# A change to a kernel

A Trainium2 kernel in raw Bass. Each change is traced through the code before it is run; then its result is given, and at the end why.

## The inputs

The reference program's inputs, by name, type and shape:

~~~text
x: float32 [3327, 256]
adj: int32 [3327, 3327]
L0_gnn_W: float32 [256, 256]
L0_gnn_r: float32 [512, 1]
L0_ffn_gate_w: float32 [256, 8]
L0_ffn_gate_b: float32 [8]
L0_ffn_W1: float32 [8, 256, 512]
L0_ffn_b1: float32 [8, 512]
L0_ffn_W2: float32 [8, 512, 256]
L0_ffn_b2: float32 [8, 256]
L1_gnn_weight: float32 [256, 256]
L1_gnn_weight_u: float32 [4, 64, 1]
L1_gnn_weight_v: float32 [4, 64, 1]
L1_gnn_bias: float32 [1, 256]
L1_gnn_proj_w: float32 [256, 256]
L1_gnn_proj_b: float32 [256]
L1_ffn_Wr: float32 [256, 8]
L1_ffn_br: float32 [8]
L1_ffn_ln_g: float32 [8, 256]
L1_ffn_ln_b: float32 [8, 256]
L1_ffn_W1: float32 [8, 256, 1024]
L1_ffn_b1: float32 [8, 1024]
L1_ffn_W2: float32 [8, 1024, 256]
L1_ffn_b2: float32 [8, 256]
~~~

## The kernel

This version passes the check below. Parts that the changes do not touch are left out, as marked.

~~~python
from contextlib import ExitStack
import concourse.bass as bass
from concourse import mybir
ALU = mybir.AluOpType
ACT = mybir.ActivationFunctionType
F32 = mybir.dt.float32
BF16 = mybir.dt.bfloat16
U8 = mybir.dt.uint8
I8 = mybir.dt.int8
U32 = mybir.dt.uint32
F8 = mybir.dt.float8e4
F8W = mybir.dt.float8e5
I32 = mybir.dt.int32
AXX = mybir.AxisListType.X
P = 128
NODES = 3327
T = 26
# ... lines 18 to 36 left out
IDLE_PRODUCTS = 32
IN_VALUES = 6
SIDES = (0, 12, T)
GROUPS = ((0, 12), (12, 21), (21, T))
# ... lines 41 to 44 left out
        self.H = heads
        self.HD = D // heads
        self.B = bins
        self.W = width
        self.NQ = 3 if heads > 1 else 2
        self.blocks = NP // width
        self.tail = NP - self.blocks * width
# ... lines 52 to 54 left out
def program(nc, x_in, adjT, w0T, w0, r0, w1, w1T, uv1, proj_wT, bias1, proj_b1,
# ... lines 56 to 58 left out
    with ctx:
        def sb(name, shape, dt=F32):
            return ctx.enter_context(nc.sbuf_tensor(name, shape, dt))
        def sem(name):
            held.append(nc.alloc_semaphore(name=name))
            return held[-1]
# ... lines 65 to 70 left out
        bank = [ctx.enter_context(nc.psum_tensor(f"bank{i}", [P, 512], F32)) for i in range(8)]
        X = sb("X", [P, T * D])
        arena = sb("arena", [P, ARENA])
        def words(start, n):
            return arena[:, start:start + n]
        mask = words(MASK_AT, MASK_WORDS).bitcast(U8)
        V = words(V_AT, T * VW)
        ident = sb("ident", [P, P])
        zeros = sb("zeros", [P, 512], BF16)
# ... lines 80 to 92 left out
        q_cols = sb("q_cols", [P, 3 * 4 * T])
# ... lines 94 to 123 left out
        def constants_gpsimd(pool):
            pool.memset(ident[:, :], 0.0).then_inc(id_zero, 1)
# ... lines 126 to 128 left out
            pool.memset(zeros[:, :], 0.0).then_inc(const_ready, 1)
# ... lines 130 to 172 left out
        class Attention:
            def __init__(self, L, tag):
# ... lines 175 to 201 left out
                self.ones_row = words(k, P)
# ... lines 203 to 207 left out
                self.qt = words(k, L.NQ * P)
# ... lines 209 to 213 left out
                RW = L.NQ * H * L.W
                self.rows = [words(k + r * RW, RW) for r in range(2)]
                k += 2 * RW
                self.slots = 2 if H > 1 else self.RING
                self.prob = [words(k + s * H * L.W, H * L.W) for s in range(self.slots)]
                k += self.slots * H * L.W
                if H > 1:
                    self.live = [words(k + s * H * L.W // 4, H * L.W // 4).bitcast(U8) for s in range(2)]
# ... lines 222 to 227 stand in the diff
                assert k <= ARENA, (tag, k)
                self.nt = L.W // P
# ... lines 230 to 259 left out
                self.bin_steps = sem(tag + "bin_steps")
                self.edge_ready = sem(tag + "edge_ready")
# ... lines 262 to 267 stand in the diff
                self.exps = sem(tag + "exps")
                self.qt_ready = sem(tag + "qt_ready")
                self.qt_copied = sem(tag + "qt_copied")
# ... lines 271 to 274 left out
                self.rows_loaded = [sem(f"{tag}rows_loaded{s}") for s in range(2)]
# ... lines 276 to 310 left out
            def values_sync(self, sp):
                wc = self.w_cols
                mats = [(w0T, w0, r0), (w1, w1T, uv1)][self.L.H > 1]
# ... lines 314 to 325 left out
            def values_vector(self, v):
                L, H = self.L, self.L.H
                v.memset(self.ones_row[:, :], 1.0).then_inc(self.reach_best, 1)
# ... lines 329 to 376 left out
            def values_scalar(self, a):
                layer_norm_sqrt(a, self)
                with a.Fori(0, PAIRS) as i:
                    for s in range(2):
                        a.wait_ge(self.tp_ready[s], i + 1 + 1)
                        a.wait_ge(self.vp_ready[s], i + 1)
                        a.copy(self.xt[s], bank[s][:, 0:D]).then_inc(self.xt_ready[s], 1)
# ... lines 384 to 464 left out
            def far_vector(self, v):
                H = self.L.H
                st = self.far_steps
                v.tensor_reduce(far[:, :], reach_all[:, 0:2 * H], AXX, ALU.max).then_inc(st, 1)
                v.tensor_tensor(edges[:, 0:H], reach_all[:, 0:H], reach_all[:, H:2 * H], ALU.add).then_inc(st, 1)
                v.wait_ge(st, 2)
                v.tensor_reduce(edges[:, H:H + 1], edges[:, 0:H], AXX, ALU.max).then_inc(st, 1)
                v.wait_ge(st, 3)
                v.scalar_tensor_tensor(out=far[:, :], in0=edges[:, H:H + 1], scalar=QUICK_REACH / QUICK_SPAN,
                                       in1=far[:, :], op0=ALU.mult, op1=ALU.max).then_inc(st, 1)
                v.wait_ge(st, 4)
                v.tensor_scalar(is_far[:, :], far[:, :], QUICK_REACH, None, ALU.is_ge)
            def own_row_tensor(self, pe):
                HT = self.L.H * T
                for s in range(2):
                    pe.wait_ge(self.vp_free[s], PAIRS + 1)
                pe.transpose(bank[0][0:HT, 0:P], s_all[:, HT:2 * HT], ident[:, :]).then_inc(self.own_turned, 1)
            def own_row_scalar(self, a):
                HT = self.L.H * T
                a.wait_ge(self.own_turned, 1)
                a.copy(self.own, bank[0][0:HT, 0:P]).then_inc(self.own_copied, 1)
            def own_row_sync(self, sp):
                HT = self.L.H * T
# ... lines 488 to 490 left out
            def reach_tensor(self, pe):
                H2 = 2 * self.L.H
                pe.wait_ge(self.reach_part, 2)
                pe.transpose(bank[7][0:H2, 0:P], reach[:, 0:H2], ident[:, :]).then_inc(self.reach_turned, 1)
# ... lines 495 to 537 left out
            def rows_vector(self, v):
                L, H, B = self.L, self.L.H, self.L.B
                HB, HT = H * B, H * T
# ... lines 541 to 560 left out
                v.tensor_tensor(m, si, m, ALU.add).then_inc(self.m_steps, 1)
                v.wait_ge(self.m_steps, 1)
                v.scalar_tensor_tensor(out=found[:, 0:HT], in0=m, scalar=SLOPE, in1=m, op0=ALU.mult, op1=ALU.max
                                       ).then_inc(self.m_steps, 1)
                v.wait_ge(self.m_steps, 2)
                v.tensor_tensor(q_cols[:, 0:HT], si, found[:, 0:HT], ALU.subtract).then_inc(self.m_steps, 1)
                v.scalar_tensor_tensor(out=q_cols[:, HT:2 * HT], in0=si, scalar=SLOPE, in1=found[:, 0:HT],
                                       op0=ALU.mult, op1=ALU.subtract).then_inc(self.m_steps, 1)
                for q in range(2):
                    v.wait_ge(self.qt_ready, q + 1)
                    last = v.tensor_copy(self.qt[0:HT, q * P:(q + 1) * P], bank[q][0:HT, 0:P]
                                         ).then_inc(self.qt_copied, 1)
            def rows_scalar(self, a):
                HT = self.L.H * T
                a.activation(d_all[:, 0:HT], s_all[:, 0:HT], ACT.Exp, scale=SLOPE)
                a.wait_ge(self.m_steps, 4)
                a.activation(q_cols[:, HT:2 * HT], q_cols[:, HT:2 * HT], ACT.Exp).then_inc(self.exps, 1)
            def rows_tensor(self, pe):
                HT = self.L.H * T
                pe.wait_ge(self.exps, 1)
                pe.wait_ge(self.cpos_done, 1)
                for q in range(2):
                    pe.transpose(bank[q][0:HT, 0:P], q_cols[:, q * HT:(q + 1) * HT], ident[:, :]
                                 ).then_inc(self.qt_ready, 1)
            def rows_sync(self, sp):
                HT = self.L.H * T
                sp.wait_ge(self.qt_copied, 2)
                sp.dma_start(qd[0:2 * HT, :].rearrange("(q r) p -> r q p", r=HT),
                             self.qt[0:HT, 0:2 * P].rearrange("r (q p) -> r q p", p=P)).then_inc(self.q_stored, 16)
                sp.wait_ge(self.q_stored, 16)
            def group_columns(self, g):
                t0, t1 = GROUPS[g]
                if g == 0:
                    return [bank[5 + (t - t0) // 8][:, at((t - t0) % 8 * 64, 64)] for t in range(t0, t1)]
                return [bank[3 + (t - t0) // 3][:, at(D + 1 + (t - t0) % 3 * 64, 64)] for t in range(t0, t1)]
            def group_count(self, pe, g, c):
                t0 = GROUPS[g][0]
                for n, col in enumerate(self.group_columns(g)):
                    a = c * NP + (t0 + n) * P
# ... lines 600 to 603 left out
            def first_count_tensor(self, pe):
                pe.wait_ge(self.edge_ready, 1)
                for b in (5, 6):
                    pe.matmul(bank[b][:, :], zeros[:, 0:P], zeros[:, :], start=True, stop=True)
# ... lines 608 to 611 left out
                    last = self.group_count(pe, 0, c)
                last.then_inc(self.counted, 1)
# ... lines 614 to 621 stand in the diff
                per = 8 if g == 0 else 3
                first = 5 if g == 0 else 3
# ... lines 624 to 629 left out
            def group_rows(self, v, g):
                t0, t1 = GROUPS[g]
                n, B = t1 - t0, self.L.B
                v.wait_ge(self.cpos_done, self.CPOS[g])
                f, m, si = found[:, t0:t1], m_row[:, t0:t1], s_all[:, T + t0:T + t1]
# ... lines 635 to 639 left out
                v.tensor_tensor(m, si, m, ALU.add).then_inc(self.m_steps, 1)
                v.wait_ge(self.m_steps, 4 * g + 1)
                v.scalar_tensor_tensor(out=f, in0=m, scalar=SLOPE, in1=m, op0=ALU.mult, op1=ALU.max
                                       ).then_inc(self.m_steps, 1)
                v.wait_ge(self.m_steps, 4 * g + 2)
                v.tensor_tensor(q_cols[:, t0:t1], si, f, ALU.subtract).then_inc(self.m_steps, 1)
                v.scalar_tensor_tensor(out=q_cols[:, T + t0:T + t1], in0=si, scalar=SLOPE, in1=f,
                                       op0=ALU.mult, op1=ALU.subtract).then_inc(self.m_steps, 1)
            def first_rows_vector(self, v):
                for k in range(IN_VALUES, PAIRS):
                    first_shift(v, k)
                v.wait_ge(self.counted, 1)
# ... lines 652 to 659 stand in the diff
                a.activation(q_cols[:, T + t0:T + t1], q_cols[:, T + t0:T + t1], ACT.Exp).then_inc(self.exps, 1)
            def first_rows_scalar(self, a):
# ... lines 662 to 667 stand in the diff
                    sp.wait_ge(self.qt_copied, 1)
                    sp.dma_start(qd[0:2 * T, :].rearrange("(q r) p -> r q p", r=T)[t0:t1],
                                 self.qt[0:t1 - t0, 0:2 * P].rearrange("r (q p) -> r q p", p=P)
# ... lines 671 to 673 left out
                sp.wait_ge(self.exps, g + 1)
                for q in range(2):
                    sp.dma_start(qd[q * T + t0:q * T + t1, :].rearrange("t p -> p t"),
                                 q_cols[:, q * T + t0:q * T + t1], allow_slow_non_contiguous=True
                                 ).then_inc(self.q_stored, 16)
                sp.wait_ge(self.q_stored, 16 + 32 * g)
            def single_sync(self, sp):
# ... lines 681 to 687 stand in the diff
                    if b == 7:
                        self.group_sync(sp, 2)
                    sp.wait_ge(self.rows_free[r], b // 2 + 1)
                    sp.dma_start(self.rows[r].rearrange("p (q w) -> p q w", w=L.W)[:, :, 0:w],
                                 q_all[:, b * L.W:b * L.W + w].partition_broadcast(P)).then_inc(self.rows_loaded[r], 16)
            def each_block(self, eng, body):
                with eng.Fori(0, self.L.blocks // 2) as bp:
                    for r in range(2):
                        body(2 * bp + r, bp, r, self.nt)
                body(self.L.blocks, self.L.blocks // 2, 0, self.L.tail // P)
            def attend_sync(self, sp):
                L = self.L
                q_all = qd[0:L.NQ * L.H * T, :].rearrange("(r t) p -> r (t p)", t=T)
                def body(b, bp, r, nt):
                    sp.wait_ge(self.rows_free[r], bp + 1)
                    w = nt * P
                    sp.dma_start(self.rows[r].rearrange("p (q w) -> p q w", w=L.W)[:, :, 0:w],
                                 q_all[:, at(b * L.W, w)].partition_broadcast(P)).then_inc(self.rows_loaded[r], 16)
                self.each_block(sp, body)
            def attend_scalar(self, a):
                L, H = self.L, self.L.H
                def body(b, bp, r, nt):
                    a.wait_ge(self.rows_loaded[r], 16 * (bp + 1))
                    with a.Fori(0, PAIRS) as i:
                        for s in range(2):
                            for h in range(H):
                                a.wait_ge(self.exp_used[h], b * T + 2 * i + s + 1)
                                a.activation(self.exp_bank[h][:, 0:nt * P], self.rows[r][:, h * L.W:h * L.W + nt * P],
# ... lines 716 to 718 left out
            def attend_vector(self, v):
                L, H, W = self.L, self.L.H, self.L.W
                def body(b, bp, r, nt):
                    w = nt * P
                    rows = self.rows[r]
                    with v.Fori(0, PAIRS) as i:
                        for s in range(2):
                            c = 2 * i + s
                            v.wait_ge(self.prob_used[s], b * PAIRS + i + 1)
                            for h in range(H):
                                v.wait_ge(self.exp_ready[h], b * T + c + 1)
                                v.scalar_tensor_tensor(
                                    out=self.prob[s][:, h * W:h * W + w], in0=rows[:, (H + h) * W:(H + h) * W + w],
                                    scalar=d_all[:, at(h * T + c, 1)], in1=self.exp_bank[h][:, 0:w],
                                    op0=ALU.mult, op1=ALU.max).then_inc(self.exp_used[h], 1)
                                v.scalar_tensor_tensor(
                                    out=self.live[s][:, h * W:h * W + w],
                                    in0=rows[:, (2 * H + h) * W:(2 * H + h) * W + w],
                                    scalar=neg_sj[:, at(h * T + c, 1)], in1=mask[:, at(c * NP + b * W, w)],
# ... lines 738 to 740 left out
                            pv = self.prob[s].rearrange("p (h w) -> p h w", w=W)[:, :, 0:w]
                            v.tensor_tensor(pv, pv, self.live[s].rearrange("p (h w) -> p h w", w=W)[:, :, 0:w],
# ... lines 743 to 767 left out
            def attend_tensor(self, pe):
                L, H, W = self.L, self.L.H, self.L.W
                cols = H * (L.HD + 1)
                def body(b, bp, r, nt):
                    pe.wait_ge(self.acc_free, b + 1)
                    for n in range(nt):
                        pe.matmul(bank[n][:, 0:cols], zeros[:, 0:P], zeros[:, 0:cols], start=True, stop=True)
                    with pe.Fori(0, PAIRS) as i:
                        for s in range(2):
                            c = 2 * i + s
                            pe.wait_ge(self.prob_ready[s], b * PAIRS + i + 1)
                            for n in range(nt):
                                for h in range(H):
                                    hw = L.HD + 1
                                    last = pe.matmul(bank[n][:, h * hw:(h + 1) * hw],
                                                     self.prob[s][:, h * W + n * P:h * W + (n + 1) * P],
# ... lines 784 to 787 left out
            RING = 8
            def each_chunk(self, eng, body):
                R = self.RING
                with eng.Fori(0, T // R) as i:
# ... lines 792 to 799 left out
                    o = self.attn_out[:, i * 2 * D:(i + 1) * 2 * D]
                    a.activation(o, o, ACT.Gelu).then_inc(self.out_ready, 1)
# ... lines 802 to 808 stand in the diff
                        a.activation(self.exp_bank[s][:, 0:nt * P], self.rows[r][:, 0:nt * P], ACT.Exp,
                                     bias=s_all[:, at(c, 1)]).then_inc(self.exp_ready[s], 1)
# ... lines 811 to 828 left out
                block_of(8, self.L.tail // P)
# ... lines 830 to 833 left out
            def single_vector(self, v, stat):
                L, W, nt_, R = self.L, self.L.W, self.nt, self.RING
                assert L.blocks == 8 and T == 3 * R + 2
                def larger(b, nt, c, q, i):
# ... lines 838 to 840 left out
                    v.scalar_tensor_tensor(out=self.prob[q][:, 0:w], in0=self.rows[r][:, W:W + w],
                                           scalar=d_all[:, at(c, 1)], in1=self.exp_bank[s][:, 0:w],
                                           op0=ALU.mult, op1=ALU.max).then_inc(self.exp_used[s], 1)
                def masked(b, nt, c, q, i):
                    w, s, used = nt * P, q % 2, b * PAIRS + R // 2 * i + q // 2
                    v.wait_ge(self.exp_used[s], used + 2)
                    v.tensor_tensor(self.prob[q][:, 0:w], self.prob[q][:, 0:w], mask[:, at(c * NP + b * W, w)],
# ... lines 848 to 872 left out
                def block_of(b, nt):
# ... lines 874 to 895 left out
                    with v.Fori(1, n) as i:
# ... lines 897 to 908 left out
                for b in range(L.blocks):
                    block_of(b, nt_)
                block_of(L.blocks, L.tail // P)
# ... lines 912 to 915 left out
                normalise(L.blocks, L.tail // P)
                add_pairs(12, PAIRS)
                stats_of(12, PAIRS)
            def single_tensor(self, pe):
                L = self.L
                def block_of(b, nt):
# ... lines 922 to 925 left out
                    for n in range(nt):
                        pe.matmul(bank[3 * r + n][:, 0:w], zeros[:, 0:P], zeros[:, 0:w], start=True, stop=True)
# ... lines 928 to 942 left out
                    pe.matmul(bank[3 * r][:, 0:64], zeros[:, 0:P], zeros[:, 0:64], start=False, stop=False,
                              skip_group_check=True).then_inc(self.acc_done[r], 1)
                for b in range(L.blocks):
# ... lines 946 to 952 stand in the diff
                    sp.wait_ge(self.x_added, i + 1)
                    sp.dma_start(xd[at(i * 2 * P, 2 * P), :].rearrange("(t p) d -> p t d", p=P),
# ... lines 955 to 957 left out
        class Signed:
            W = 512
            NT = W // P
            BLOCKS = NP // W
            STEP = 4
            STEPS = T // STEP
            HC = 65
            KW = 3 * HC
            def __init__(self, A, tag):
                self.A, self.H = A, A.L.H
                assert self.BLOCKS == 6 and NP - 6 * self.W == self.W // 2 and T == 4 * self.STEPS + 2
                k = WORK_AT
                pw = T * 2 * self.KW // 2
                self.parts = [words(k + s * pw, pw).bitcast(BF16) for s in range(2)]
                k += 2 * pw
# ... lines 973 to 979 stand in the diff
                    self.split.append([words(k, size), words(k + size, size)])
                    k += 2 * size
# ... lines 982 to 984 left out
                self.sums = words(k, self.NT * 2 * self.HC)
                k += self.NT * 2 * self.HC
# ... lines 987 to 990 left out
                self.row_steps = sem(tag + "row_steps")
                self.scale_steps = sem(tag + "scale_steps")
# ... lines 993 to 999 stand in the diff
                self.split_used = [sem(f"{tag}split_used{s}") for s in range(3)]
                self.bank_free = [sem(f"{tag}bank_free{r}") for r in range(2)]
                self.fold_steps = sem(tag + "fold_steps")
                self.waited = {e: sem(tag + "waited_" + e) for e in ("a", "dve", "pe")}
                start_at_one.extend(self.row_used + [self.pos_ready, self.parts_ready] + self.neg_ready + self.split_used + self.bank_free)
            def each_block(self, eng, body):
                with eng.Fori(0, self.BLOCKS // 2) as j:
                    for r in range(2):
                        body(j, r, self.NT)
                body(self.BLOCKS // 2, 0, self.NT // 2)
            def row_sync(self, sp):
                H = self.H
                flat = qd.rearrange("r p -> (r p)")
                with sp.Fori(0, H) as h:
                    def body(j, r, nt):
                        sp.wait_ge(self.row_used[r], h * (4 - r) + j + 1)
                        sp.dma_start(self.row[r][:, 0:nt * P],
                                     flat[at(((2 * H + h) * T) * P + (2 * j + r) * self.W, nt * P)]
                                     .partition_broadcast(P)).then_inc(self.row_loaded[r], 16)
                    self.each_block(sp, body)
            def sign_scalar(self, a):
                H, W = self.H, self.W
# ... lines 1022 to 1024 left out
                a.activation(q_cols[:, 0:2 * H * T], q_cols[:, 0:2 * H * T], ACT.Exp).then_inc(self.exp_ready, 1)
                a.activation(self.steep_sj, s_all[:, 0:H * T], ACT.Copy, scale=STEEP).then_inc(self.steep_ready, 1)
                a.wait_ge(self.steep_ready, 1)
                for h in range(H):
                    def body(j, r, nt, h=h):
# ... lines 1030 to 1040 stand in the diff
                                                    self.row[r][:, 0:nt * P], ACT.Sigmoid, scale=STEEP,
                                                    bias=self.steep_sj[:, h * T + c + q:h * T + c + q + 1],
                                                    saturate=False)
                            last.then_inc(self.sign_ready[slot], 1)
# ... lines 1045 to 1052 stand in the diff
                c0 = group * self.STEP
                f = self.scaled.rearrange("p (k c x) -> p k c x", k=2, c=self.STEP)[:, :, 0:chunks, :]
                out_ = self.parts[h % 2][:, at(c0 * 2 * self.KW, chunks * 2 * self.KW)].rearrange(
                    "p (c k g x) -> p k c g x", c=chunks, k=2, g=3)
                return c0, h * 7 + group, f, out_
            def part_scale(self, v, h, group, chunks):
# ... lines 1059 to 1062 left out
                for kind, e in enumerate((self.exp_sj, d_all)):
                    last = v.tensor_tensor(f[:, kind, :, :], vals,
# ... lines 1065 to 1067 left out
            def part_round(self, v, h, group, chunks, g):
                _, nth, f, out_ = self.part_views(h, group, chunks)
                v.wait_ge(self.scale_steps, nth * 4 + 2 * g + 1)
                v.tensor_copy(out_[:, :, :, g, :], f).then_inc(self.scale_steps, 1)
            def part_rest(self, v, h, group, chunks):
                _, nth, f, out_ = self.part_views(h, group, chunks)
                v.wait_ge(self.scale_steps, nth * 4 + 2)
                v.tensor_tensor(f, f, out_[:, :, :, 0, :], ALU.subtract).then_inc(self.scale_steps, 1)
            def part_low(self, v, h, group, chunks):
                _, nth, f, out_ = self.part_views(h, group, chunks)
# ... lines 1078 to 1086 left out
            def split_vector(self, v):
                H, W, NT, HC = self.H, self.W, self.NT, self.HC
                HT, st = H * T, self.row_steps
                si, top, low = s_all[:, HT:2 * HT], m_row[:, 0:HT], found[:, 0:HT]
                for h in range(H):
                    v.tensor_scalar(top[:, h * T:(h + 1) * T], si[:, h * T:(h + 1) * T], reach_all[:, h:h + 1], None,
                                    ALU.add).then_inc(st, 1)
                v.wait_ge(st, H)
                v.scalar_tensor_tensor(out=low, in0=top, scalar=SLOPE, in1=top, op0=ALU.mult, op1=ALU.max
                                       ).then_inc(st, 1)
                v.wait_ge(st, H + 1)
                v.tensor_tensor(q_cols[:, 0:HT], si, low, ALU.subtract).then_inc(st, 1)
                v.scalar_tensor_tensor(out=q_cols[:, HT:2 * HT], in0=si, scalar=SLOPE, in1=low, op0=ALU.mult,
                                       op1=ALU.subtract).then_inc(st, 1)
# ... lines 1101 to 1104 left out
                def step(b, k, c, chunks, nt, sslot, sn, slot, n_slot, nth):
                    w = nt * P // 4
                    def ring(t):
                        return t.bitcast(U32).rearrange("p (q w) -> p q w", w=W // 4)[:, 0:chunks, 0:w]
                    m = m32[:, at(c * NW, chunks * NW)].rearrange("p (q w) -> p q w", w=NW)[:, :, at(k * (W // 4), w)]
                    sg = ring(self.sign[sslot])
                    pos, neg = (ring(t) for t in self.split[slot])
                    v.wait_ge(self.sign_ready[sslot], sn + 1)
                    v.wait_ge(self.split_used[slot], n_slot + 1)
                    v.scalar_tensor_tensor(out=pos, in0=sg, scalar=1, in1=m, op0=ALU.logical_shift_left,
                                           op1=ALU.bitwise_and).then_inc(self.pos_ready, 1)
                    v.scalar_tensor_tensor(out=neg, in0=sg, scalar=0x08080808, in1=m, op0=ALU.bitwise_xor,
                                           op1=ALU.bitwise_and).then_inc(self.neg_ready[slot], 1)
# ... lines 1118 to 1120 left out
                def fold_sum(first, last, h, k, j, r, nt):
                    if first == 0:
                        v.wait_ge(self.split_used[2], h * 7 + k + 2)
                    for n in range(first, min(last, nt)):
                        done = v.tensor_reduce(self.sums[:, n * 2 * HC:(n + 1) * 2 * HC]
                                               .rearrange("p (k x) -> p k x", k=2),
                                               bank[r * NT + n][:, 0:6 * HC]
                                               .rearrange("p (k g x) -> p k x g", k=2, g=3), AXX, ALU.add)
                        if n == nt - 1:
                            done.then_inc(st_, 1)
                            v.wait_ge(st_, (h * 7 + k) * 7 + 1)
                            v.sem_inc(self.bank_free[r], 1)
                def fold_scale(h, k, j, r, nt):
                    ac = q_cols[:, 0:2 * H * T].rearrange("p (k q) -> p q k", k=2)[:, at(h * T + k * NT, nt), :]
# ... lines 1135 to 1153 left out
                def fold_out(h, k, j, r, nt):
                    base = (h * 7 + k) * 7
                    xh = X[:, at(k * NT * D, nt * D)].rearrange("p (n d) -> p n d", d=D)[:, :, at(h * 64, 64)]
# ... lines 1157 to 1160 left out
                def fold(*block):
                    fold_sum(0, 4, *block)
                    for f in (fold_scale, fold_kinds, fold_den, fold_inverse, fold_norm, fold_out):
                        f(*block)
                def first_block():
                    for c in range(2):
                        step(0, 0, 4 * c, 4, NT, c, 0, c, 0, c)
                        self.scale_group(v, 0, 1 + c, 4)
                    for c in range(2):
                        step(0, 0, 8 + 4 * c, 4, NT, c, 1, c, 1, 2 + c)
                        self.scale_group(v, 0, 3 + c, 4)
# ... lines 1172 to 1186 stand in the diff
                    fold_kinds(*earlier)
# ... lines 1188 to 1194 stand in the diff
                    fold_norm(*earlier)
                    step(b, k, 20, 4, nt, 1, b * 3 + 2, 1, b * 3 + 2, b * 7 + 5)
# ... lines 1197 to 1218 stand in the diff
                    for p in range(2):
# ... lines 1220 to 1226 stand in the diff
                                pe.wait_ge(self.pos_ready, b * 7 + st + 2)
                                pe.wait_ge(self.neg_ready[slot], nth + 2)
                                pe.sem_inc(self.waited["pe"], 1)
                                for q in range(4 if st < self.STEPS else 2):
                                    c = st * 4 + q
# ... lines 1232 to 1238 stand in the diff
                                last.then_inc(self.split_used[slot], 1)
                        self.each_block(pe, body)
        class Experts:
            def __init__(self, hidden, tag, weights_at, scratch_at, second_norm):
                self.HID, self.tag, self.second_norm = hidden, tag, second_norm
# ... lines 1244 to 1346 left out
                self.exps = sem(tag + "exps")
# ... lines 1348 to 1402 left out
            def route_vector(self, v):
# ... lines 1404 to 1406 left out
                def step(ins):
                    n[0] += 1
                    ins.then_inc(r, 1)
                    v.wait_ge(r, n[0])
# ... lines 1411 to 1433 left out
                def spread(a):
# ... lines 1435 to 1455 left out
                v.wait_ge(self.exps, 2)
# ... lines 1457 to 1525 left out
            def route_scalar(self, a):
                layer_norm_sqrt(a, self)
                if self.second_norm:
                    a.wait_ge(self.var_ready, 2)
                    a.activation(self.scale_x, self.scale_x, ACT.Sqrt).then_inc(self.sd_ready, 1)
                def turned(i):
                    for s in range(2):
                        a.wait_ge(self.tp_ready[s], i + 2)
                        a.copy(self.xt[s], bank[s][:, 0:D]).then_inc(self.xt_ready[s], 1)
# ... lines 1535 to 1540 left out
                with a.Fori(0, 3) as i:
                    turned(i)
                if self.second_norm:
                    a.wait_ge(self.x_spilled, 16)
                a.wait_ge(self.scales_ready, 1)
                with a.Fori(3, PAIRS) as i:
                    turned(i)
                    scaled(i - 3)
                with a.Fori(PAIRS - 3, PAIRS) as i:
                    scaled(i)
                a.wait_ge(self.picked, 3)
                a.activation(self.posx, self.posx, ACT.Exp).then_inc(self.exps, 1)
                a.activation(self.e2, self.e2, ACT.Exp).then_inc(self.exps, 1)
            def route_tensor(self, pe):
                pe.wait_ge(self.loaded, 32)
                def turn(i, s):
                    pe.wait_ge(self.xn_ready[s], i + 2)
                    pe.wait_ge(self.xt_ready[s], i + 1)
                    for k in range(KC):
                        last = pe.transpose(bank[s][:, k * P:(k + 1) * P], self.xn[s][:, k * P:(k + 1) * P],
                                            ident[:, :])
                    last.then_inc(self.tp_ready[s], 1)
                def logits_of(i, s):
                    pe.wait_ge(self.xt_ready[s], i + 2)
                    for k in range(KC):
                        last = pe.matmul(bank[2][:, at((2 * i + s) * E, E)], self.xt[s][:, k * P:(k + 1) * P],
                                         self.gate[:, k * E:(k + 1) * E], start=(k == 0), stop=(k == KC - 1))
                    last.then_inc(self.lg_done, 1)
# ... lines 1569 to 1575 stand in the diff
                    for s in range(2):
                        turn(i + s, 1 - s)
# ... lines 1578 to 1585 left out
                pe.matmul(bank[5][:, 0:2 * SLOT_TILES], zeros[:, 0:P], zeros[:, 0:2 * SLOT_TILES],
# ... lines 1587 to 1598 left out
            def tiles_sync(self, sp, w1m, b1m, b2m):
# ... lines 1600 to 1605 left out
                if not self.second_norm:
                    sp.dma_start(self.b1, b1m).then_inc(self.b_loaded, 16)
                sp.dma_start(self.b2, b2m.partition_broadcast(P)).then_inc(self.b_loaded, 16)
                with sp.Fori(0, RUN_TILES // 2 - 1) as i:
# ... lines 1610 to 1636 left out
            def tiles_tensor(self, pe):
                HID, HC = self.HID, self.HC
# ... lines 1639 to 1684 left out
            def tiles_scalar(self, a):
                HC = self.HC
                def keep_x(g, s):
                    if not self.second_norm:
                        a.copy(self.rxt[s], bank[4][:, 0:D]).then_inc(self.xgt_ready[s], 1)
# ... lines 1690 to 1737 left out
        def layer_norm_stats(v, sems, nth=1, done=False):
# ... lines 1739 to 1744 left out
            st = stats[:, :].rearrange("p (t k) -> p t k", k=6)
            half_sum, half_diff, m2 = mv[:, 0:T], mv[:, T:2 * T], mv[:, 2 * T:3 * T]
            v.tensor_tensor(half_sum, st[:, :, 1], st[:, :, 4], ALU.add).then_inc(sems.aggr, 1)
            v.tensor_tensor(half_diff, st[:, :, 1], st[:, :, 4], ALU.subtract).then_inc(sems.aggr, 1)
            v.tensor_tensor(m2, st[:, :, 2], st[:, :, 5], ALU.add).then_inc(sems.aggr, 1)
# ... lines 1750 to 1770 left out
        with nc.Block() as block:
            @block.sync
            def _(sp):
# ... lines 1774 to 1776 left out
            def _(a):
                A0.values_sync(a)
            @block.tensor
            def _(pe):
                give_ones(pe, a0_ones[1::2])
            @block.gpsimd
            def _(pool):
# ... lines 1784 to 1786 left out
        with nc.Block() as block:
            @block.sync
            def _(sp):
                give_ones(sp, x0_ones)
                for t in (xs, xd, out):
                    sp.dma_start(t[NP:NP + P, :], zeros[:, :].bitcast(F32)).then_inc(spare_clean, 16)
# ... lines 1793 to 1796 left out
            def _(pool):
# ... lines 1798 to 1803 left out
            def _(v):
# ... lines 1805 to 1811 left out
            def _(a):
# ... lines 1813 to 1816 left out
            def _(pe):
# ... lines 1818 to 1822 left out
        def experts_blocks(X_, totals, next_ones, gate_w, gate_b, w1m, b1m, w2m, b2m, ln=None):
            with nc.Block() as block:
                @block.sync
                def _(sp):
                    X_.route_sync(sp, gate_w, gate_b, b1m, w2m, totals[0], ln)
                @block.gpsimd
                def _(pool):
                    X_.route_gpsimd(pool)
                @block.vector
                def _(v):
                    X_.route_vector(v)
                @block.scalar
                def _(a):
                    X_.route_scalar(a)
                @block.tensor
                def _(pe):
                    X_.route_tensor(pe)
            with nc.Block() as block:
                @block.sync
                def _(sp):
# ... lines 1843 to 1845 left out
                def _(pool):
                    X_.tiles_gpsimd(pool, totals)
                @block.vector
                def _(v):
                    X_.tiles_vector(v)
                @block.scalar
                def _(a):
                    X_.tiles_scalar(a)
                @block.tensor
                def _(pe):
# ... lines 1856 to 1864 left out
        with nc.Block() as block:
            @block.sync
            def _(sp):
# ... lines 1868 to 1871 left out
            def _(v):
# ... lines 1873 to 1877 left out
            def _(a):
# ... lines 1879 to 1883 left out
            def _(pe):
# ... lines 1885 to 1891 left out
        with nc.Block() as block:
            @block.sync
            def _(sp):
# ... lines 1895 to 1901 left out
            def _(v):
# ... lines 1903 to 1910 left out
            def _(a):
# ... lines 1912 to 1918 left out
            def _(pe):
                with pe.If(pe.value_load(is_far[0:1, 0:1], min_val=0, max_val=1) > 0):
                    A1.count_tensor(pe)
                    A1.rows_tensor(pe)
                    pe.wait_ge(A1.qt_copied, 2)
# ... lines 1924 to 1928 left out
def kernel(x, adj, L0_gnn_W, L0_gnn_r, L0_ffn_gate_w, L0_ffn_gate_b, L0_ffn_W1, L0_ffn_b1, L0_ffn_W2, L0_ffn_b2,
# ... lines 1930 to 1942 left out
    r0 = np.asarray(L0_gnn_r).reshape(2, D)
# ... lines 1944 to 1982 left out
~~~

## The check

Each version is built for the chip and then run in the instruction-level simulator with its race detector on. The run must end, and the outputs must be finite and agree with the reference within bounds. A version can fail by a data race, a semaphore race, a deadlock, NaN or inf, wrong values, a read of memory that it has not written, or a refusal by the build. The simulator fills memory that was never written with NaN and refuses most reads of bytes that still belong to an earlier tile. The race detector takes semaphore waits and drains, with what follows from them, as order. Queue order serves between TensorE's matmuls and transposes, except in the row-tile case below; on another engine it does not order a compute instruction's write after an earlier compute instruction's read, whatever the distance. It also counts as data races, when nothing orders them, two engines on one PSUM bank and 32-partition quadrant, reads included; two matmuls from different row tiles of one tiling mode into one bank and quadrant; and two Pool instructions in which different Q7 cores both read or both write the same 16 partitions, the cores being counted from each operand's start partition. A wait on an engine's compute instruction covers its earlier compute instructions. Most reads of SBUF or PSUM bytes last written under another tensor's name are refused, padding included.

## Change 1, to the kernel above

~~~diff
--- before.py
+++ after.py
@@ -222,6 +222,7 @@
                     k += 2 * H * L.W // 4
                 else:
                     self.attn_out = words(k, T * D)
+                    self.spread = [words(k + q * L.W, L.W) for q in range(2)]
                     k += T * D
                     self.exp_spare = words(k, 1)
                     k += 1
@@ -262,6 +263,9 @@
                 self.above_ready = sem(tag + "above_ready")
                 self.cpos_done = sem(tag + "cpos_done")
                 self.counted = sem(tag + "counted")
+                self.spread_diag = sem(tag + "spread_diag")
+                self.spread_done = sem(tag + "spread_done")
+                self.row_kept = sem(tag + "row_kept")
                 self.found_done = sem(tag + "found_done")
                 self.top_done = sem(tag + "top_done")
                 self.m_steps = sem(tag + "m_steps")
@@ -614,8 +618,12 @@
                 pe.wait_ge(self.exps, 1)
                 t0, t1 = GROUPS[0]
                 for q in range(2):
-                    pe.transpose(bank[7][0:t1 - t0, q * P:(q + 1) * P], q_cols[:, q * T + t0:q * T + t1], ident[:, :]
+                    pe.transpose(bank[4][0:t1 - t0, q * P:(q + 1) * P], q_cols[:, q * T + t0:q * T + t1], ident[:, :]
                                  ).then_inc(self.qt_ready, 1)
+                for q in range(2):
+                    pe.wait_ge(self.spread_diag, q + 1)
+                    pe.matmul(bank[6 + q][:, 0:self.nt * P], self.ones_row, self.spread[q], start=True, stop=True
+                              ).then_inc(self.spread_done, 1)
             def group_found(self, v, g):
                 t0, t1 = GROUPS[g]
                 n, B = t1 - t0, self.L.B
@@ -652,8 +660,18 @@
                 self.group_found(v, 0)
                 self.group_rows(v, 0)
                 t0, t1 = GROUPS[0]
+                for q in range(2):
+                    if q == 1:
+                        v.wait_ge(self.exps, 1)
+                    for n in range(self.nt):
+                        last = v.tensor_scalar(self.spread[q][:, n * P:(n + 1) * P], ident[:, :],
+                                               q_cols[:, q * T + n:q * T + n + 1], None, ALU.mult)
+                    last.then_inc(self.spread_diag, 1)
+                v.wait_ge(self.spread_done, 2)
+                v.tensor_copy(self.rows[0][:, self.L.W:2 * self.L.W], bank[7][:, 0:self.L.W]).then_inc(self.row_kept, 1)
                 v.wait_ge(self.qt_ready, 2)
-                v.tensor_copy(self.qt[0:t1 - t0, 0:2 * P], bank[7][0:t1 - t0, 0:2 * P]).then_inc(self.qt_copied, 1)
+                v.tensor_copy(self.qt[0:t1 - t0, 0:2 * P], bank[4][0:t1 - t0, 0:2 * P]).then_inc(self.qt_copied, 1)
+                v.wait_ge(self.row_kept, 2)
             def group_scalar(self, a, g):
                 t0, t1 = GROUPS[g]
                 a.wait_ge(self.m_steps, 4 * g + 4)
@@ -662,6 +680,9 @@
                 a.wait_ge(self.reach_part, 2)
                 a.activation(d_all[:, 0:T], s_all[:, 0:T], ACT.Exp, scale=SLOPE)
                 self.group_scalar(a, 0)
+                a.wait_ge(self.spread_done, 1)
+                a.copy(self.rows[0][:, 0:self.L.W], bank[6][:, 0:self.L.W]).then_inc(self.row_kept, 1)
+                a.wait_ge(self.row_kept, 2)
             def group_sync(self, sp, g):
                 t0, t1 = GROUPS[g]
                 if g == 0:
@@ -681,7 +702,7 @@
                 L = self.L
                 q_all = qd[0:2 * T, :].rearrange("(r t) p -> r (t p)", t=T)
                 self.group_sync(sp, 0)
-                for b in range(L.blocks + 1):
+                for b in range(1, L.blocks + 1):
                     r, w = b % 2, L.W if b < L.blocks else L.tail
                     if b == 4:
                         self.group_sync(sp, 1)
@@ -802,7 +823,8 @@
             def single_scalar(self, a):
                 def block_of(b, nt):
                     r = b % 2
-                    a.wait_ge(self.rows_loaded[r], 16 * (b // 2 + 1))
+                    if b > 0:
+                        a.wait_ge(self.rows_loaded[r], 16 * ((b + 1) // 2))
                     def chunk(c, q, i):
                         s, used = q % 2, b * PAIRS + self.RING // 2 * i + q // 2
                         a.wait_ge(self.exp_used[s], used + 1)
@@ -946,7 +968,7 @@
                     block_of(b, self.nt)
                 block_of(L.blocks, L.tail // P)
                 pe.wait_ge(self.banks_free[1], L.blocks // 2 + 1)
-                with pe.Fori(0, IDLE_PRODUCTS):
+                for _ in range(IDLE_PRODUCTS):
                     pe.matmul(bank[5][:, :], zeros[:, 0:P], zeros[:, :], start=True, stop=True)
             def gelu_sync(self, sp):
                 with sp.Fori(0, PAIRS) as i:
@@ -973,7 +995,7 @@
                 self.row = [words(k + r * self.W, self.W) for r in range(2)]
                 k += 2 * self.W
                 sw = self.STEP * self.W // 4
-                self.sign = [words(k + s * sw, sw) for s in range(2)]
+                self.sign = [words(k + s * sw, sw) for s in range(2)] + [zeros]
                 k += 2 * sw
                 self.split = []
                 for size in (sw, sw, sw // 2):
@@ -993,7 +1015,7 @@
                 self.parts_ready = sem(tag + "parts_ready")
                 self.row_loaded = [sem(f"{tag}row_loaded{r}") for r in range(2)]
                 self.row_used = [sem(f"{tag}row_used{r}") for r in range(2)]
-                self.sign_ready = [sem(f"{tag}sign_ready{s}") for s in range(2)]
+                self.sign_ready = [sem(f"{tag}sign_ready{s}") for s in range(3)]
                 self.pos_ready = sem(tag + "pos_ready")
                 self.steep_ready = sem(tag + "steep_ready")
                 self.neg_ready = [sem(f"{tag}neg_ready{s}") for s in range(3)]
@@ -1030,11 +1052,7 @@
                         b = h * 7 + 2 * j + r
                         def step(st, chunks, slot):
                             c = 4 * st
-                            if st == 0:
-                                a.wait_ge(self.neg_ready[2], b + 1)
-                            else:
-                                a.wait_ge(self.neg_ready[slot], b * 3 + st // 2 + 1)
-                            a.wait_ge(self.pos_ready, b * 7 + max(st - 1, 0) + 1)
+                            a.wait_ge(self.neg_ready[slot], (b if slot == 2 else b * 3 + st // 2) + 1)
                             a.sem_inc(self.waited["a"], 1)
                             for q in range(chunks):
                                 last = a.activation(self.sign[slot].bitcast(F8W)[:, q * W:q * W + nt * P],
@@ -1045,8 +1063,8 @@
                         a.wait_ge(self.row_loaded[r], (h * (4 - r) + j + 1) * 16)
                         for st in range(self.STEPS):
                             step(st, 4, st % 2)
-                        step(self.STEPS, 2, 0)
-                        a.wait_ge(self.sign_ready[0], b * 4 + 4)
+                        step(self.STEPS, 2, 2)
+                        a.wait_ge(self.sign_ready[2], b + 1)
                         a.sem_inc(self.row_used[r], 1)
                     self.each_block(a, body)
             def part_views(self, h, group, chunks):
@@ -1172,15 +1190,15 @@
                     for c in range(2):
                         step(0, 0, 16 + 4 * c, 4, NT, c, 2, c, 2, 4 + c)
                         self.scale_group(v, 0, 5 + c, 4 - 2 * c)
-                    step(0, 0, T - 2, 2, NT, 0, 3, 2, 0, 6)
+                    step(0, 0, T - 2, 2, NT, 2, 0, 2, 0, 6)
                     self.scale_group(v, 1, 0, 4)
                 def block_(h, k, nt, earlier):
                     b = h * 7 + k
                     part = (v, h + 1, k, 4 if nt == NT else 2) if h + 1 < H else None
-                    step(b, k, 0, 4, nt, 0, b * 4, 0, b * 3, b * 7)
+                    step(b, k, 0, 4, nt, 0, b * 3, 0, b * 3, b * 7)
                     step(b, k, 4, 4, nt, 1, b * 3, 1, b * 3, b * 7 + 1)
                     fold_sum(0, 2, *earlier)
-                    step(b, k, 8, 4, nt, 0, b * 4 + 1, 0, b * 3 + 1, b * 7 + 2)
+                    step(b, k, 8, 4, nt, 0, b * 3 + 1, 0, b * 3 + 1, b * 7 + 2)
                     fold_sum(2, 4, *earlier)
                     fold_scale(*earlier)
                     step(b, k, 12, 4, nt, 1, b * 3 + 1, 1, b * 3 + 1, b * 7 + 3)
@@ -1188,7 +1206,7 @@
                     if part:
                         self.part_scale(*part)
                     fold_den(*earlier)
-                    step(b, k, 16, 4, nt, 0, b * 4 + 2, 0, b * 3 + 2, b * 7 + 4)
+                    step(b, k, 16, 4, nt, 0, b * 3 + 2, 0, b * 3 + 2, b * 7 + 4)
                     fold_inverse(*earlier)
                     if part:
                         self.part_round(*part, 0)
@@ -1197,22 +1215,24 @@
                     if part:
                         self.part_rest(*part)
                     fold_out(*earlier)
-                    step(b, k, T - 2, 2, nt, 0, b * 4 + 3, 2, b, b * 7 + 6)
+                    step(b, k, T - 2, 2, nt, 2, b, 2, b, b * 7 + 6)
                     if part:
                         self.part_round(*part, 1)
                         self.part_low(*part)
                 for h in range(H):
-                    tail = (6, 3, 0, NT // 2)
+                    r0, r1 = h % 2, 1 - h % 2
                     if h == 0:
                         first_block()
                     else:
-                        block_(h, 0, NT, (h - 1, *tail))
+                        block_(h, 0, NT, (h - 1, 6, 3, r1, NT // 2))
                     with v.Fori(0, 2) as j:
-                        block_(h, 2 * j + 1, NT, (h, 2 * j, j, 0, NT))
-                        block_(h, 2 * j + 2, NT, (h, 2 * j + 1, j, 1, NT))
-                    block_(h, 5, NT, (h, 4, 2, 0, NT))
-                    block_(h, 6, NT // 2, (h, 5, 2, 1, NT))
-                fold(H - 1, *tail)
+                        block_(h, 2 * j + 1, NT, (h, 2 * j, j, r0, NT))
+                        block_(h, 2 * j + 2, NT, (h, 2 * j + 1, j, r1, NT))
+                    block_(h, 5, NT, (h, 4, 2, r0, NT))
+                    block_(h, 6, NT // 2, (h, 5, 2, r1, NT))
+                fold(H - 1, 6, 3, (H - 1) % 2, NT // 2)
+                v.wait_ge(self.neg_ready[2], H * 7 + 1)
+                v.memset(zeros[:, :].bitcast(F32), 0.0)
             def products_tensor(self, pe):
                 H, W, NT, KW = self.H, self.W, self.NT, self.KW
                 with pe.Fori(0, H // 2) as hp:
@@ -1220,7 +1240,8 @@
                         h = 2 * hp + p
                         def body(j, r, nt):
                             b = h * 7 + 2 * j + r
-                            pe.wait_ge(self.bank_free[r], h * (4 - r) + j + 1)
+                            rb = (p + r) % 2
+                            pe.wait_ge(self.bank_free[rb], 7 * hp + (0, 0, 3, 4)[2 * p + r] + j + 1)
                             for st in range(self.STEPS + 1):
                                 slot, nth = (st % 2, b * 3 + st // 2) if st < self.STEPS else (2, b)
                                 pe.wait_ge(self.parts_ready, h * 7 + st + 2)
@@ -1232,7 +1253,7 @@
                                     for n in range(nt):
                                         for kind in range(2):
                                             last = pe.matmul(
-                                                bank[r * NT + n][:, kind * KW:(kind + 1) * KW],
+                                                bank[rb * NT + n][:, kind * KW:(kind + 1) * KW],
                                                 self.split[slot][kind].bitcast(F8)[:, q * W + n * P:q * W + (n + 1) * P],
                                                 self.parts[p][:, (2 * c + kind) * KW:(2 * c + kind + 1) * KW],
                                                 start=(c == 0 and kind == 0), stop=False, skip_group_check=True)
@@ -1569,7 +1590,7 @@
                     idle_product()
                 def idle_product():
                     pe.matmul(bank[6][:, :], zeros[:, 0:P], zeros[:, :], start=True, stop=True)
-                with pe.Fori(0, IDLE_PRODUCTS if self.second_norm else 4):
+                for _ in range(48 if self.second_norm else 12):
                     idle_product()
                 turn(0, 0)
                 with pe.Fori(0, PAIRS - 1) as i:
~~~

### Trace

1. The hunks, in order.
- `self.spread`: two [P, W] views at the start of `attn_out` in the arena.
- Three new semaphores: `spread_diag`, `spread_done`, `row_kept`.
- PE: q transposes move from bank 7 to bank 4; two fp32 matmuls of `ones_row` by `spread[q]` go into banks 6 and 7.
- Vector: six `tensor_scalar` from `ident` and `q_cols` into `spread`; copy of bank 7 to `rows[0][:, W:2W]`; qt copy reads bank 4; wait on `row_kept`.
- Scalar: copy of bank 6 to `rows[0][:, 0:W]`, with waits.
- Sync: the row load for b = 0 is dropped; the scalar `rows_loaded` counts shift.
- PE idle loops are unrolled (banks 5 and 6).
- Signed: third sign slot `zeros`, third `sign_ready`; the scalar waits change; sign counts become b * 3 and b.
- Signed fold and products: bank half alternates with head parity; `zeros` is cleared at the end.

2. Shapes. `bank[3 * r + n]` and `L.blocks == 8` fit W = 384, nt = 3, tail = 3328 - 3072 = 256. `spread` takes 768 words of `attn_out`'s T * D, so k does not grow. The matmul writes 384 fp32 columns, inside one 512-column bank. Row j of ones.T @ diag is the three q columns laid along the free axis, which is what the dropped load gave for block 0. Operands are SBUF in, PSUM out: legal.

3. Who orders the transposes in bank 4? PE writes it after `exps` >= 1. The Vector copy waits `qt_ready` >= 2. The next visible writer is block 1's zero matmul on banks 3 to 5. PE reaches it behind block 0, whose products need probabilities made by later Vector instructions than the copy. The exact PE waits are left out, but `prob` is produced on Vector after that copy, so a wait on it covers the copy. No fault appears.

4. Are banks 6 and 7 free? Bank 6 held group 0's counts for t = 8..11. `group_found` reads them on Vector before the m steps; PE writes bank 6 only after `spread_diag` >= 1, a later Vector increment. Scalar reads bank 6 after `spread_done` >= 1, Vector reads bank 7 after 2. Scalar then waits `row_kept` >= 2 before any `exp_bank` write, and Vector also waits 2 before reading `rows[0]`. The two copies write disjoint halves. Closed.

5. Now the inputs of the `spread` writes. `group_rows(v, 0)` ends with
`v.tensor_tensor(q_cols[:, t0:t1], si, f, ALU.subtract).then_inc(self.m_steps, 1)` and then `v.scalar_tensor_tensor(out=q_cols[:, T + t0:T + t1], ...).then_inc(self.m_steps, 1)`.
With g = 0 these bring `m_steps` to 3 and 4. The last Vector wait before them is `v.wait_ge(self.m_steps, 4 * g + 2)`, value 2. The function ends there, as the next printed line is `def first_rows_vector`.

6. What follows on Vector in the caller? `t0, t1 = GROUPS[0]`, then the q loop. For q = 0 the `if q == 1` wait is skipped, so the first new instruction is
`v.tensor_scalar(self.spread[0][:, 0:128], ident[:, :], q_cols[:, 0:1], None, ALU.mult)`.
It reads column 0 of `q_cols`, written by the instruction with increment 3. Is there a wait on `m_steps` >= 3, or anything that follows from it? The Vector queue has none. The `exps` wait, which does follow from `m_steps` >= 4 through `a.wait_ge(self.m_steps, 4 * g + 4)`, comes only at q = 1, after all three q = 0 reads (columns 0, 1, 2).

7. Can queue order carry it? The Trainium skill's Vector engine page says that the DRAIN between Vector operations does not make a same-engine read after write safe, and measures a [P, 1] per-partition scalar read stale when the two are adjacent. Here one `scalar_tensor_tensor` stands between, a case in which that page saw the staleness gone on silicon. The check, however, takes semaphore waits and drains as order, and does not let queue order alone place a Vector compute instruction's read after an earlier Vector compute instruction's write. The surrounding code waits even at a distance: `masked` waits `exp_used` though other work may lie between. So the pair, write of `q_cols[:, 0:12]` and read of `q_cols[:, 0:1]`, is unordered on Vector. This is a data race on every schedule, as no branch avoids it.

8. The q = 1 reads: `v.wait_ge(self.exps, 1)` covers scalar's in-place Exp of `q_cols[:, T:T + 12]`, and with it m step 4. Closed.

9. Row counts after the dropped load. Sync b = 1 waits `rows_free[1]` >= 1; b = 2 waits `rows_free[0]` >= 2, reached after block 0. Scalar waits: b = 1 for 16 on slot 1, b = 2 for 16 * (3 // 2) = 16 on slot 0, b = 8 for 64 with loads 2, 4, 6, 8. They agree.

10. Signed slots. Slot 0 is used at st 0, 2, 4 and slot 1 at 1, 3, 5; the scalar waits are b * 3 + st // 2 + 1 against `neg_ready`, which starts at one. The n-th reuse waits for n negs. The removed `pos_ready` wait is covered because pos precedes neg on Vector. Slot 2 waits b + 1. Vector's `sn` values are b * 3 + 0, 1, 2 and b. `zeros` has 1024 bytes per partition and two chunks of 512 one-byte values fill it exactly. Whether `bitcast` works on the handle `zeros` rather than on a slice is not shown. The final memset waits `neg_ready[2]` >= 29 for H = 4, so all reads of it are over.

11. Signed banks. For p = 0 half 0 is used by k = 0, 2, 4, 6 (four) and half 1 by three; for p = 1 the reverse. PE waits 7 * hp + (0, 0, 3, 4)[2p + r] + j + 1. At hp = 0, p = 1, r = 0: half 1, 3 + 1 = 4, that is three earlier folds plus the initial one. At p = 1, r = 1: half 0, 4 + 1 = 5. At the end k = 6, h = 3 lies in half 1, and `fold(H - 1, 6, 3, (H - 1) % 2, ...)` reads half 1. Consistent.

12. Idle products write banks 5 and 6 in the same queue places as before with a static count, after the same visible waits. No new buffer is involved.

13. Ranking. The missing wait on `m_steps` >= 3 before the q = 0 reads is certain by the printed lines and is met in the first attention layer, before anything in Signed. The handle's `bitcast` is only a possibility. The forecast is a data race on `q_cols` between two Vector instructions.

Verdict before the run: it fails with a data race (chance of passing: 17 in 100).

### Result

The version failed with a data race.

~~~text
RaceCondition: Single-core race (core 0)
READ(q_cols) without proper synchronization with prior op WRITE(q_cols) which is DVE instruction #146, but this READ is only synchronized with DVE instructions through #145.
Prior Instruction I-684 : DVE TensorTensor wait:S[a0_m_steps]>=2 out=[dt.float32@q_cols_set:[[312, 128], [1, 12]]] in=[dt.float32@s_all_set+26:[[208, 128], [1, 12]], dt.float32@found_set:[[104, 128], [1, 12]]] op=AluOpType.subtract  update:S[a0_m_steps]++1
Current Instruction I-686 : DVE TensorScalarPtr out=[dt.float32@arena_set+37049:[[44184, 128], [1, 128]]] in=[dt.float32@ident_set:[[128, 128], [1, 128]], dt.float32@q_cols_set:[[312, 128], [1, 1]]] op0=AluOpType.mult reverse0=False op1=AluOpType.bypass reverse1=False apply_transpose=False is_tensor_scalar_addr=False is_scalar_tensor_tensor=False is_tensor_tensor_scan=False negate_second_output=False 
~~~

## Trying a fix

Steps 5 to 7 found this fault. Prior I-684, DVE #146, is the `ALU.subtract` into `q_cols` columns 0 to 11, issued after `a0_m_steps` >= 2; I-686 reads column 0 while synchronised only through #145. The repair has to supply a Vector wait or an explicit Vector drain before the q = 0 products.

~~~diff
--- before.py
+++ after.py
@@ -661,4 +661,5 @@
                 self.group_rows(v, 0)
                 t0, t1 = GROUPS[0]
+                v.wait_ge(self.m_steps, 4)
                 for q in range(2):
                     if q == 1:
~~~

Group 0 brings `m_steps` to exactly 4, so the wait covers increment 3 and all three column reads. Both increments stand earlier in the Vector queue, so it cannot deadlock, and group 1's increments come after it. The q = 1 wait on `exps` stays. The remaining risk is a second fault behind the first, in the reuse of bank 4, of `zeros` as a sign slot, or of the arena words, where some ordering lines are left out. Chance of passing: 80 in 100.

The patched version passed the check.

The run confirms the added wait and shows no second fault in the simulator; the patched version was not run on a chip. The patch cures the fault and keeps every part of the change. It counts one increment more than the q = 0 reads need: by the printed counts value 3 covers them, though no run tried it. No run tested the other hunks alone.

## Why change 1 failed

The rule that decides the case is the check's: waits and drains order a Vector read after a Vector write, and queue order does not. Before the change the printed reader of group 0's `q_cols[:, 0:12]` sat on another engine: the PE transpose, behind `exps` >= 1, which follows from `m_steps` >= 4.

On a chip the harm is unclear. The Trainium skill's Vector engine page measures a [P, 1] scalar read stale when adjacent to its writer, and says one intervening DVE op removed that; one stands between here. It also says that AWS's compiler wants a semaphore for such a pair. This pair on a chip was not run.

The trace in hindsight. The forecast was right, by the real cause, and steps 5 to 7 decided it. The recounts hold: 16 * ((8 + 1) // 2) = 64 against four loads, 3 + 1 = 4 and 4 + 1 = 5 for `bank_free`, two chunks of 512 bytes in `zeros`. The patched version keeps those parts, so its pass settles for the simulator the doubt in step 10 about `bitcast` on the handle `zeros`. Steps 3 and 4 lean on left-out lines (the PE waits, `group_found`, the earlier reader of bank 7); the pass bears them out in the simulator only.

To carry over. When a change adds a Vector instruction that reads, as scalar or tensor, what an earlier Vector instruction wrote, find a wait or drain that covers that write, on every branch and on the first trip of the loop. The wait may be on the write's own increment, on the increment of a later compute instruction of the same engine, or on one that follows from either; a wait that starts at the second trip does not cover the first.
